# A change to a kernel

A Trainium2 kernel in Tile for eight cores. Each change is traced through the code before it is run; then its result is given, and at the end why.

## The reference

~~~python
import numpy as np
import jax
import jax.numpy as jnp
def _softmax(x, axis=-1):
    return jax.nn.softmax(x, axis=axis)
def _gelu(x):
    return jax.nn.gelu(x, approximate=True)
def _silu(x):
    return jax.nn.silu(x)
def _sigmoid(x):
    return jax.nn.sigmoid(x)
def _layernorm(x, axis=-1, eps=1e-05):
    m = jnp.mean(x, axis=axis, keepdims=True)
    v = jnp.var(x, axis=axis, keepdims=True)
    return (x - m) / jnp.sqrt(v + eps)
def _scatter_add(tgt, idx, src, axis=0):
    return tgt.at[idx].add(src)
def _segment_sum(src, seg, n):
    return jax.ops.segment_sum(src, seg, n)
kernel_name = 'mk_recurrent_d1_jaxref_r8_259761'
def setup_float32(seed: int=0):
    np.random.seed(seed)
    _w = jnp.asarray
    def _L0_attn_setup():
        import jax, jax.numpy as jnp
        import numpy as np
        HID = 256
        H = 16
        KVH = 8
        D = HID // H
        WIN = 128
        KEEP = 0.33
        HOPS = 2
        ALPHA = 0.7
        NEG = -10000.0
        def _build_tls_mask(x):
            B, S, _ = x.shape
            norm = jnp.linalg.norm(x, axis=-1)
            mean = jnp.mean(x, axis=1, keepdims=True)
            mnorm = jnp.linalg.norm(mean, axis=-1)
            div = -jnp.sum(x * mean, axis=-1) / (norm * mnorm + 1e-06)
            score = ALPHA * norm + (1.0 - ALPHA) * div
            k = max(1, int(KEEP * S))
            _, idx = jax.lax.top_k(score, k)
            lm = jnp.zeros((B, S), bool).at[jnp.arange(B)[:, None], idx].set(True)
            for _ in range(HOPS):
                lm = lm | jnp.pad(lm[:, :-1], ((0, 0), (1, 0))) | jnp.pad(lm[:, 1:], ((0, 0), (0, 1)))
            i = jnp.arange(S)[:, None]
            j = jnp.arange(S)[None, :]
            causal = j <= i
            local = i - j < WIN
            mask = causal & (local | lm[:, None, :])
            return mask[:, None]
        key = jax.random.key(0)
        ks = jax.random.split(key, 5)
        B, S = (2, 256)
        s = 0.02
        return {'hidden_states': jax.random.normal(ks[0], (B, S, HID), jnp.float32), 'Wq': jax.random.normal(ks[1], (HID, HID), jnp.float32) * s, 'Wk': jax.random.normal(ks[2], (HID, KVH * D), jnp.float32) * s, 'Wv': jax.random.normal(ks[3], (HID, KVH * D), jnp.float32) * s, 'Wo': jax.random.normal(ks[4], (HID, HID), jnp.float32) * s}
    _L0_attn_in = _L0_attn_setup()
    def _L0_ffn_setup():
        import jax, jax.numpy as jnp
        import numpy as np
        D_MODEL = 256
        D_FF = 1024
        def absmean_quant(w):
            scale = jnp.mean(jnp.abs(w))
            mask = (jnp.abs(w) >= scale * 0.7).astype(w.dtype)
            return jnp.sign(w) * mask
        key = jax.random.key(0)
        k_x, k_w1, k_w2 = jax.random.split(key, 3)
        x = jax.random.normal(k_x, (4, 512, D_MODEL), dtype=jnp.float32)
        w1 = jax.random.normal(k_w1, (D_FF, D_MODEL), dtype=jnp.float32)
        b1 = jnp.zeros((D_FF,), dtype=jnp.float32)
        w2 = jax.random.normal(k_w2, (D_MODEL, D_FF), dtype=jnp.float32)
        b2 = jnp.zeros((D_MODEL,), dtype=jnp.float32)
        return {'x': x, 'w1': w1, 'b1': b1, 'w2': w2, 'b2': b2}
    _L0_ffn_in = _L0_ffn_setup()
    _d = {'L0_attn_hidden_states': _L0_attn_in['hidden_states'], 'L0_attn_Wq': _L0_attn_in['Wq'], 'L0_attn_Wk': _L0_attn_in['Wk'], 'L0_attn_Wv': _L0_attn_in['Wv'], 'L0_attn_Wo': _L0_attn_in['Wo'], 'L0_ffn_w1': _L0_ffn_in['w1'], 'L0_ffn_b1': _L0_ffn_in['b1'], 'L0_ffn_w2': _L0_ffn_in['w2'], 'L0_ffn_b2': _L0_ffn_in['b2']}
    _x0 = _d['L0_attn_hidden_states']
    _d['L0_attn_hidden_states'] = jax.random.normal(jax.random.fold_in(jax.random.key(0), 1), (4, 1024, 256), dtype=_x0.dtype)
    del _x0
    return _d
def reference_float32(L0_attn_hidden_states, L0_attn_Wq, L0_attn_Wk, L0_attn_Wv, L0_attn_Wo, L0_ffn_w1, L0_ffn_b1, L0_ffn_w2, L0_ffn_b2):
    def _L0_attn_ref(hidden_states, Wq, Wk, Wv, Wo):
        import jax, jax.numpy as jnp
        import numpy as np
        HID = 256
        H = 16
        KVH = 8
        D = HID // H
        WIN = 128
        KEEP = 0.33
        HOPS = 2
        ALPHA = 0.7
        NEG = -10000.0
        def _build_tls_mask(x):
            B, S, _ = x.shape
            norm = jnp.linalg.norm(x, axis=-1)
            mean = jnp.mean(x, axis=1, keepdims=True)
            mnorm = jnp.linalg.norm(mean, axis=-1)
            div = -jnp.sum(x * mean, axis=-1) / (norm * mnorm + 1e-06)
            score = ALPHA * norm + (1.0 - ALPHA) * div
            k = max(1, int(KEEP * S))
            _, idx = jax.lax.top_k(score, k)
            lm = jnp.zeros((B, S), bool).at[jnp.arange(B)[:, None], idx].set(True)
            for _ in range(HOPS):
                lm = lm | jnp.pad(lm[:, :-1], ((0, 0), (1, 0))) | jnp.pad(lm[:, 1:], ((0, 0), (0, 1)))
            i = jnp.arange(S)[:, None]
            j = jnp.arange(S)[None, :]
            causal = j <= i
            local = i - j < WIN
            mask = causal & (local | lm[:, None, :])
            return mask[:, None]
        B, S, _ = hidden_states.shape
        q = (hidden_states @ Wq).reshape(B, S, H, D).transpose(0, 2, 1, 3)
        k = (hidden_states @ Wk).reshape(B, S, KVH, D).transpose(0, 2, 1, 3)
        v = (hidden_states @ Wv).reshape(B, S, KVH, D).transpose(0, 2, 1, 3)
        k = jnp.repeat(k, H // KVH, axis=1)
        v = jnp.repeat(v, H // KVH, axis=1)
        mask = _build_tls_mask(hidden_states)
        scale = 1.0 / np.sqrt(D).astype(np.float32)
        scores = jnp.einsum('bhqd,bhkd->bhqk', q, k) * scale
        scores = scores + jnp.where(mask, jnp.float32(0.0), jnp.float32(NEG))
        probs = jax.nn.softmax(scores.astype(jnp.float32), axis=-1).astype(q.dtype)
        out = jnp.einsum('bhqk,bhkd->bhqd', probs, v)
        out = out.transpose(0, 2, 1, 3).reshape(B, S, HID)
        return out @ Wo
    def _L0_ffn_ref(x, w1, b1, w2, b2):
        import jax, jax.numpy as jnp
        import numpy as np
        D_MODEL = 256
        D_FF = 1024
        def absmean_quant(w):
            scale = jnp.mean(jnp.abs(w))
            mask = (jnp.abs(w) >= scale * 0.7).astype(w.dtype)
            return jnp.sign(w) * mask
        w1_q = absmean_quant(w1)
        w2_q = absmean_quant(w2)
        h = jnp.einsum('bsd,fd->bsf', x, w1_q) + b1
        h = jax.nn.gelu(h, approximate=False)
        out = jnp.einsum('bsf,df->bsd', h, w2_q) + b2
        return out
    x = L0_attn_hidden_states
    xn = _layernorm(x, axis=-1)
    s = _L0_attn_ref(xn, L0_attn_Wq, L0_attn_Wk, L0_attn_Wv, L0_attn_Wo)
    g = _silu(_L0_ffn_ref(xn, L0_ffn_w1, L0_ffn_b1, L0_ffn_w2, L0_ffn_b2))
    x = x + s * g
    return x
_drawn_inputs = setup_float32
def setup_float32(seed=0):
    import zlib
    import numpy as np
    out = dict(_drawn_inputs(seed))
    spreads = {'L0_ffn_b1': (0.0, 0.8), 'L0_ffn_b2': (0.0, 0.8)}
    factors = {}
    for name, (base, spread) in spreads.items():
        noise = np.random.default_rng([zlib.crc32(name.encode()), seed]).standard_normal(out[name].shape)
        drawn = base * np.exp(spread * noise) if base else spread * noise
        out[name] = jnp.asarray(drawn.astype(out[name].dtype))
    for name, factor in factors.items():
        out[name] = (out[name] * factor).astype(out[name].dtype)
    return out
def setup_inputs():
    return {k: jnp.asarray(v).astype(jnp.bfloat16) for k, v in setup_float32(0).items()}
def reference(**inputs):
    out = reference_float32(**{k: v.astype(jnp.float32) for k, v in inputs.items()})
    return jax.tree.map(lambda v: v.astype(jnp.bfloat16), out)
~~~

## The kernel

This version passes the check below.

~~~python
import numpy as np
import concourse.bass as bass
import concourse.tile as tile
from concourse import mybir
BF = mybir.dt.bfloat16
F32 = mybir.dt.float32
I32 = mybir.dt.int32
U16 = mybir.dt.uint16
ALU = mybir.AluOpType
ACT = mybir.ActivationFunctionType
BF_NP = mybir.dt.np(BF)
ET = mybir.EngineType
def input_shard_spec():
    return {"L0_attn_hidden_states": (("core_a", "core_b"), None, None)}
def _const_tables():
    tok = (2 * np.arange(64)[None, :] + np.arange(2)[:, None]).reshape(128)
    q = np.arange(64)[None, :]
    masks = np.zeros((2, 128, 2, 64), np.float32)
    for par in range(2):
        diag = tok[:, None] <= (2 * q + par)
        masks[par, :, 0] = diag
        masks[par, :, 1] = ~diag
    i, j = tok[:, None], tok[None, :]
    cst = np.zeros((128, 4, 128), np.float32)
    cst[:, 0] = np.eye(128)
    cst[:, 1] = np.abs(i - j) <= 2
    cst[:, 2] = (j + 128 - i) <= 2
    cst[:, 3] = (i + 128 - j) <= 2
    return masks.astype(BF_NP), cst.astype(BF_NP), np.eye(128, dtype=np.float32)
def kernel(tc, ins, outs):
    nc = tc.nc
    x = ins["L0_attn_hidden_states"]
    Wq, Wk, Wv, Wo = (ins["L0_attn_" + n] for n in ("Wq", "Wk", "Wv", "Wo"))
    w1, b1, w2, b2 = (ins["L0_ffn_" + n] for n in ("w1", "b1", "w2", "b2"))
    out = outs[0]
    V, S, T, G, SY = nc.vector, nc.scalar, nc.tensor, nc.gpsimd, nc.sync
    masks_np, cst_np, eye_np = _const_tables()
    masks_d = nc.inline_tensor(masks_np, name="c_masks")
    cst_d = nc.inline_tensor(cst_np, name="c_cst")
    eye_d = nc.inline_tensor(eye_np, name="c_eye")
    pools = []
    def pool(p):
        pools.append(p)
        return p.__enter__()
    cp = pool(tc.sbuf_pool(name="const", bufs=1))
    wp = pool(tc.sbuf_pool(name="work", bufs=2))
    pp = pool(tc.sbuf_pool(name="probs", bufs=1))
    sc = pool(tc.psum_pool(name="psc", bufs=2))
    av = pool(tc.psum_pool(name="pav", bufs=2))
    ms = pool(tc.psum_pool(name="pms", bufs=2))
    man = tc.manual_schedule(engines={ET.Activation})
    man.__enter__()
    def ct(shape, dt, name):
        return cp.tile(shape, dt, name=name)
    xk = ct([128, 8, 256], BF, "xk")
    xv = x[0].rearrange("(a q h) d -> h q a d", a=8, h=2)
    SY.dma_start(out=xk[0:64, 0:2, :], in_=xv[0, :, 0:2, :])
    S.dma_start(out=xk[64:128, 0:2, :], in_=xv[1, :, 0:2, :])
    cst = ct([128, 4, 128], BF, "cst")
    SY.dma_start(out=cst[:], in_=cst_d[:])
    ident = cst[:, 0, :]
    wq = ct([128, 2, 256], BF, "wq")
    wk = ct([128, 2, 128], BF, "wk")
    wv = ct([128, 2, 128], BF, "wv")
    S.dma_start(out=wk[:], in_=Wk.rearrange("(c p) n -> p c n", p=128))
    SY.dma_start(out=wq[:], in_=Wq.rearrange("(c p) n -> p c n", p=128))
    par_pe = T.partition_id() % 2
    par_sy = SY.partition_id() % 2
    for t0, t1 in ((2, 4), (4, 8)):
        SY.dma_start(out=xk[0:64, t0:t1, :], in_=xv[0, :, t0:t1, :])
        S.dma_start(out=xk[64:128, t0:t1, :], in_=xv[1, :, t0:t1, :])
        if t0 == 2:
            S.dma_start(out=wv[:], in_=Wv.rearrange("(c p) n -> p c n", p=128))
    w1n = ct([128, 8, 256], BF, "w1n")
    w2n = ct([128, 2, 1024], BF, "w2n")
    SY.dma_start(out=w1n[:], in_=w1.rearrange("(c p) d -> p c d", p=128))
    msk = ct([128, 2, 64], BF, "msk")
    SY.dma_start(out=msk[:], in_=masks_d[bass.ds(par_sy, 1)].rearrange("o p a q -> (o p) a q"))
    eye = ct([128, 128], F32, "eye")
    SY.dma_start(out=eye[:], in_=eye_d[:])
    SY.dma_start(out=w2n[:], in_=w2.rearrange("(c p) f -> p c f", p=128))
    b1r = ct([1, 1024], BF, "b1r")
    b2r = ct([1, 256], BF, "b2r")
    SY.dma_start(out=b1r[:], in_=b1[:].unsqueeze(0))
    SY.dma_start(out=b2r[:], in_=b2[:].unsqueeze(0))
    WoP = ct([128, 2, 256], BF, "WoP")
    SY.dma_start(out=WoP[:], in_=Wo.rearrange("(s p) c -> p s c", p=128))
    xo = ct([128, 4, 256], BF, "xo")
    xov = x[0].rearrange("(t m h) d -> h m t d", t=4, h=2)
    SY.dma_start(out=xo[:], in_=xov[bass.ds(par_sy, 1)].rearrange("o m t d -> (o m) t d"))
    warm = ct([128, 1], F32, "warm")
    V.memset(warm[:], 1.0)
    S.activation(warm[:], warm[:], ACT.Sqrt)
    eps = ct([128, 1], F32, "eps")
    V.memset(eps[:], 1e-5)
    ones = ct([128, 128], BF, "ones")
    G.memset(ones[:], 1.0)
    onesf = ct([128, 128], F32, "onesf")
    G.memset(onesf[:], 1.0)
    orow = ct([1, 512], BF, "orow")
    G.memset(orow[:], 1.0)
    WkP = ct([128, 2, 2, 4, 32], BF, "WkP")
    WqP = ct([128, 2, 2, 2, 4, 32], BF, "WqP")
    G.memset(WkP[:], 0.0)
    V.memset(WqP[:], 0.0)
    for c in range(2):
        G.tensor_copy(WkP[:, c, :, :, 0:16], wk[:, c, :].rearrange("p (s j d) -> p s j d", s=2, j=4))
    for c in range(2):
        for s in range(2):
            G.tensor_copy(
                WqP[:, c, s, :, :, 0:16],
                wq[:, c, 128 * s : 128 * s + 128].rearrange("p (j e d) -> p e j d", j=4, e=2),
            )
    KT = [ct([128, 2, 256], BF, f"KT{t}") for t in range(4)]
    QT = [ct([128, 2, 2, 128], BF, f"QT{t}") for t in range(4)]
    Va = [ct([128, 2, 8, 17], BF, f"Va{t}") for t in range(4)]
    Vl = [ct([128, 2, 8, 17], BF, f"Vl{t}") for t in range(4)]
    xn = [ct([128, 2, 256], BF, f"xn{t}") for t in range(4)]
    xT = ct([128, 2, 4, 2, 2, 64], BF, "xT")
    mv = ct([128, 8, 2], F32, "mv")
    rs = ct([128, 8], F32, "rs")
    ve = ct([128, 8], F32, "ve")
    for t in range(4):
        G.memset(Va[t][:, :, :, 16:17], 1.0)
    def rsqrt(y, v, n, iters):
        iv = wp.tile([128, n], I32, name="nr_i", tag=f"nri{n}")
        a = wp.tile([128, n], F32, name="nr_a", tag=f"nra{n}")
        V.tensor_scalar(iv[:], v.bitcast(I32), 1, None, ALU.logical_shift_right)
        V.tensor_scalar(y.bitcast(I32), iv[:], -1.0, 1597463007.0, ALU.mult, ALU.add)
        for _ in range(iters):
            V.tensor_tensor(a[:], y, y, ALU.mult)
            V.scalar_tensor_tensor(a[:], a[:], -0.5, v, ALU.mult, ALU.mult)
            V.scalar_tensor_tensor(y, a[:], 1.5, y, ALU.add, ALU.mult)
    def stats(t):
        st = wp.tile([128, 2, 6], F32, name="st")
        for a in range(2):
            V.bn_stats(st[:, a, :], xk[:, 2 * t + a, :])
            V.bn_aggr(mv[:, 2 * t + a, :], st[:, a, :])
    def rstd0():
        sd = ct([128, 2], F32, "sd0")
        S.activation(sd[:], mv[:, 0:2, 1], ACT.Sqrt, bias=eps[:])
        V.reciprocal(rs[:, 0:2], sd[:])
        V.tensor_scalar(ve[:, 0:2], mv[:, 0:2, 1], 1e-5, None, ALU.add)
    def rstd123(t0, t1):
        sl = slice(2 * t0, 2 * t1)
        V.tensor_scalar(ve[:, sl], mv[:, sl, 1], 1e-5, None, ALU.add)
        rsqrt(rs[:, sl], ve[:, sl], 2 * (t1 - t0), 2)
    def norm(t):
        for a in range(2):
            k = 2 * t + a
            V.tensor_scalar(xn[t][:, a, :], xk[:, k, :], mv[:, k, 0:1], rs[:, k : k + 1], ALU.subtract, ALU.mult)
        pt = ms.tile([128, 2, 256], BF, name="pt", tag="ms")
        for a in range(2):
            for c in range(2):
                T.transpose(pt[:, c, 128 * a : 128 * a + 128], xn[t][:, a, 128 * c : 128 * c + 128], ident)
        V.tensor_copy(xT[:, :, t].rearrange("p c u h q -> p c (u h q)"), pt[:])
    def proj(t):
        pk = ms.tile([128, 2, 256], F32, name="pk", tag="ms")
        for s in range(2):
            for c in range(2):
                T.matmul(
                    pk[:, s, :], WkP[:, c, s].rearrange("p j d -> p (j d)"), xT[:, c, t].rearrange("p u h q -> p (u h q)"),
                    start=(c == 0), stop=(c == 1),
                )
        if t < 1:
            S.copy(KT[t][:], pk[:])
        else:
            V.tensor_copy(KT[t][:], pk[:])
        pq = ms.tile([128, 4, 128], F32, name="pq", tag="ms")
        for se in range(4):
            for c in range(2):
                T.matmul(
                    pq[:, se, :], WqP[:, c, se // 2, se % 2].rearrange("p j d -> p (j d)"),
                    xT[:, c, t, :, bass.ds(par_pe, 1), :].rearrange("p u o q -> p u (o q)"),
                    start=(c == 0), stop=(c == 1),
                )
        V.tensor_copy(QT[t][:].rearrange("p s e q -> p (s e) q"), pq[:])
    def projv(t):
        pv = ms.tile([128, 2, 128], F32, name="pv", tag="ms")
        for a in range(2):
            for c in range(2):
                T.matmul(pv[:, a, :], xT[:, c, t, a].rearrange("p h q -> p (h q)"), wv[:, c, :], start=(c == 0), stop=(c == 1))
        V.tensor_copy(Va[t][:, :, :, 0:16], pv[:].rearrange("p a (g d) -> p a g d", g=8))
    P = {}
    def unit(t, kb, half):
        n = 64 if kb == 2 * t + 1 else 128
        tk, a = kb // 2, kb % 2
        with tc.high_priority():
            ps = sc.tile([128, 2, 512], F32, name="ps", tag="sc")
            for s in range(2):
                for jl in range(2):
                    j = 2 * half + jl
                    T.matmul(
                        ps[:, jl, 2 * n * s : 2 * n * (s + 1)],
                        KT[tk][32 * j : 32 * j + 16, s, 128 * a : 128 * a + 128],
                        QT[t][32 * j : 32 * j + 16, s, :, 128 - n : 128],
                        start=True, stop=True,
                    )
            pr = pp.tile([128, 2, 2, 2, n], BF, name="P", tag=f"P{n}", bufs=24 if n == 128 else 6)
            S.activation(pr[:].rearrange("p j s e q -> p j (s e q)"), ps[:, :, 0 : 4 * n], ACT.Exp, scale=0.25)
        P[t, kb, half] = pr
    lm = ct([128, 8], F32, "lm")
    MK = ct([128, 8, 128], BF, "MK")
    def select_scores():
        pm = ms.tile([128, 2], F32, name="pm", tag="ms")
        for c in range(2):
            for kb in range(8):
                T.matmul(pm[:, c : c + 1], xn[kb // 2][:, kb % 2, 128 * c : 128 * c + 128], ones[:, 0:1], start=(kb == 0), stop=(kb == 7))
        mean = ct([128, 2], F32, "mean")
        V.tensor_scalar(mean[:], pm[:], 1.0 / 1024, None, ALU.mult)
        mhl = ct([128, 2, 2], BF, "mhl")
        V.tensor_copy(mhl[:, :, 0], mean[:])
        V.tensor_tensor(mhl[:, :, 1], mean[:], mhl[:, :, 0], ALU.subtract)
        sq = ct([128, 2], F32, "sq")
        V.tensor_tensor(sq[:], mean[:], mean[:], ALU.mult)
        pd = ms.tile([128, 9, 2], F32, name="pd", tag="ms")
        for kb in range(8):
            for c in range(2):
                T.matmul(pd[:, kb, :], xT[:, c, kb // 2, kb % 2].rearrange("p h q -> p (h q)"), mhl[:, c, :], start=(c == 0), stop=(c == 1))
        T.matmul(pd[:, 8, :], onesf[:], sq[:], start=True, stop=True)
        dot = ct([128, 9], F32, "dot")
        V.tensor_reduce(dot[:], pd[:], axis=mybir.AxisListType.X, op=ALU.add)
        v9 = ct([128, 9], F32, "v9")
        y9 = ct([128, 9], F32, "y9")
        V.tensor_copy(v9[:, 0:8], mv[:, :, 1])
        V.tensor_copy(v9[:, 8:9], dot[:, 8:9])
        V.tensor_scalar(v9[:], v9[:], 1e-30, None, ALU.max)
        rsqrt(y9[:], v9[:], 9, 3)
        V.tensor_tensor(y9[:], y9[:], v9[:], ALU.mult)
        a8 = ct([128, 8], F32, "a8")
        V.tensor_tensor(a8[:], rs[:], rs[:], ALU.mult)
        V.scalar_tensor_tensor(a8[:], a8[:], -0.5, ve[:], ALU.mult, ALU.mult)
        V.scalar_tensor_tensor(a8[:], a8[:], 1.5, rs[:], ALU.add, ALU.mult)
        nrm = ct([128, 8], F32, "nrm")
        V.scalar_tensor_tensor(nrm[:], y9[:, 0:8], 16.0, a8[:], ALU.mult, ALU.mult)
        den = ct([128, 8], F32, "den8")
        V.tensor_scalar(den[:], nrm[:], y9[:, 8:9], 1e-6, ALU.mult, ALU.add)
        V.reciprocal(den[:], den[:])
        V.scalar_tensor_tensor(den[:], den[:], -0.3, dot[:, 0:8], ALU.mult, ALU.mult)
        scr = ct([128, 8], F32, "scr")
        V.scalar_tensor_tensor(scr[:], nrm[:], 0.7, den[:], ALU.mult, ALU.add)
        return scr
    def select_rank(scr):
        row = ct([128, 1024], F32, "row")
        for h in range(2):
            pr = ms.tile([128, 512], F32, name="prw", tag="ms")
            for k in range(4):
                kb = 4 * h + k
                T.matmul(pr[:, 128 * k : 128 * k + 128], scr[:, kb : kb + 1].to_broadcast([128, 128]), eye[:], start=True, stop=True)
            V.tensor_copy(row[:, 512 * h : 512 * h + 512], pr[:])
        C = ct([128, 8, 1024], BF, "C")
        for ib in range(8):
            V.tensor_scalar(C[:, ib, :], row[:], scr[:, ib : ib + 1], None, ALU.is_lt)
        pk = ms.tile([128, 8], F32, name="prk", tag="ms")
        for jb in range(8):
            for ib in range(8):
                T.matmul(pk[:, jb : jb + 1], C[:, ib, 128 * jb : 128 * jb + 128], ones[:, 0:1], start=(ib == 0), stop=(ib == 7))
        l0 = ct([128, 10], BF, "l0")
        G.memset(l0[:], 0.0)
        V.tensor_scalar(l0[:, 1:9], pk[:], 336.5, None, ALU.is_lt)
        pl = ms.tile([128, 8], F32, name="pl", tag="ms")
        for k in range(3):
            T.matmul(pl[:], cst[:, (2, 1, 3)[k], :], l0[:, k : k + 8], start=(k == 0), stop=(k == 2))
        V.tensor_scalar(lm[:], pl[:], 0.5, None, ALU.is_gt)
        for kb in range(8):
            V.tensor_scalar(MK[:, kb, 64:128], msk[:, 1, :], lm[:, kb : kb + 1], None, ALU.max)
        for kb in range(7):
            G.tensor_scalar(
                Vl[kb // 2][:, kb % 2].rearrange("p g d -> p (g d)"), Va[kb // 2][:, kb % 2].rearrange("p g d -> p (g d)"),
                lm[:, kb : kb + 1], 1.0, ALU.mult, ALU.mult,
            )
    def mask(t, kb, half):
        pr = P[t, kb, half]
        v = pr[:].rearrange("p j s e q -> p (j s e) q")
        if kb == 2 * t:
            m = MK[:, kb : kb + 1, :].to_broadcast([128, 8, 128])
        elif kb == 2 * t + 1:
            m = MK[:, 0:1, 0:64].to_broadcast([128, 8, 64])
        elif kb == 2 * t - 1:
            v, m = v[:, :, 0:64], MK[:, kb : kb + 1, 64:128].to_broadcast([128, 8, 64])
        else:
            return
        eng = G if half and t < 3 else V
        eng.tensor_tensor(v, v, m, ALU.mult)
    O = {}
    def attn_kb(t, kb, half):
        fresh = t not in O
        if fresh:
            O[t] = av.tile([128, 16, 17], F32, name="O", tag="O")
        o = O[t]
        tk, a = kb // 2, kb % 2
        pr = P[t, kb, half]
        if kb == 2 * t:
            parts = [(0, 128, 0, Va)]
        elif kb == 2 * t + 1:
            parts = [(64, 128, 0, Va)]
        elif kb == 2 * t - 1:
            parts = [(0, 64, 0, Va), (64, 128, 64, Vl)]
        else:
            parts = [(0, 128, 0, Vl)]
        for s in range(2):
            for jl in range(2):
                for e in range(2):
                    for q0, q1, p0, vv in parts:
                        j = 2 * half + jl
                        T.matmul(
                            o[q0:q1, 8 * s + 2 * j + e, :], pr[:, jl, s, e, p0 : p0 + q1 - q0], vv[tk][:, a, 4 * s + j, :],
                            start=fresh, stop=True, skip_group_check=True,
                        )
                        fresh = False
    def attn_out(t):
        o = O[t]
        R = wp.tile([128, 16], F32, name="R")
        V.reciprocal(R[:], o[:, :, 16])
        On = wp.tile([128, 16, 16], BF, name="On")
        V.tensor_tensor(On[:], o[:, :, 0:16], R[:].unsqueeze(2).to_broadcast([128, 16, 16]), ALU.mult)
        pt = ms.tile([128, 2, 128], BF, name="pot", tag="ms")
        for c in range(2):
            T.transpose(pt[:, c, :], On[:, 8 * c : 8 * c + 8, :].rearrange("p h d -> p (h d)"), ident)
        OT = wp.tile([128, 2, 128], BF, name="OT")
        V.tensor_copy(OT[:], pt[:])
        po = ms.tile([128, 256], F32, name="po", tag="ms")
        for c in range(2):
            T.matmul(po[:], OT[:, c, :], WoP[:, c, :], start=(c == 0), stop=(c == 1))
        return po
    w1T = ct([128, 2, 1024], BF, "w1T")
    w2T = ct([128, 8, 256], BF, "w2T")
    hT = ct([128, 8, 512], BF, "hT")
    Gt = [ct([128, 256], F32, f"G{t}") for t in range(4)]
    def quant(w, n):
        wf = w[:].rearrange("p a b -> p (a b)")
        ab = wp.tile([128, 2048], BF, name="ab", bufs=1)
        V.tensor_scalar(ab[:].bitcast(U16), wf.bitcast(U16), 0x7FFF, None, ALU.bitwise_and)
        ps = ms.tile([128, 1], F32, name="psum_abs", tag="ms")
        for k in range(16):
            T.matmul(ps[:], ab[:, 128 * k : 128 * k + 128], ones[:, 0:1], start=(k == 0), stop=(k == 15))
        sm = ct([128, 1], F32, f"abs{n}")
        V.tensor_copy(sm[:], ps[:])
        pth = ms.tile([128, 1], F32, name="pth", tag="ms")
        T.matmul(pth[:], onesf[:], sm[:], start=True, stop=True)
        th = ct([128, 2], F32, f"th{n}")
        V.tensor_scalar(th[:, 0:1], pth[:], 0.7 / 262144.0, None, ALU.mult)
        V.tensor_scalar(th[:, 1:2], pth[:], -0.7 / 262144.0, None, ALU.mult)
        wa = wp.tile([128, 2048], BF, name="wa", bufs=1)
        wb = wp.tile([128, 2048], BF, name="wb", bufs=1)
        q = ct([128, 2048], BF, f"wq{n}")
        V.tensor_scalar(wa[:], wf, th[:, 0:1], -1.0, ALU.is_ge, ALU.add)
        V.tensor_scalar(wb[:], wf, th[:, 1:2], None, ALU.is_gt)
        for k in range(2):
            sl = slice(1024 * k, 1024 * k + 1024)
            G.tensor_tensor(q[:, sl], wa[:, sl], wb[:, sl], ALU.add)
        return q
    def w1_transpose(q1):
        for h in range(2):
            for c in range(2):
                pt = ms.tile([128, 512], BF, name="pw", tag="ms")
                for k in range(4):
                    fc = 4 * h + k
                    T.transpose(pt[:, 128 * k : 128 * k + 128], q1[:, 256 * fc + 128 * c : 256 * fc + 128 * c + 128], ident)
                V.tensor_copy(w1T[:, c, 512 * h : 512 * h + 512], pt[:])
    def w2_transpose(q2):
        for h in range(4):
            pt = ms.tile([128, 2, 256], BF, name="pw", tag="ms")
            for k in range(2):
                fc = 2 * h + k
                for c in range(2):
                    T.transpose(pt[:, k, 128 * c : 128 * c + 128], q2[:, 1024 * c + 128 * fc : 1024 * c + 128 * fc + 128], ident)
            V.tensor_copy(w2T[:, 2 * h : 2 * h + 2, :], pt[:])
    def ffn1():
        for g in range(4):
            ps = sc.tile([128, 2, 512], F32, name="ps", tag="sc")
            for k in range(2):
                fc = 2 * g + k
                T.matmul(ps[:, k, :], b1r[:, 128 * fc : 128 * fc + 128], orow[:], start=True, stop=False)
            for k in range(2):
                fc = 2 * g + k
                for c in range(2):
                    T.matmul(
                        ps[:, k, :], w1T[:, c, 128 * fc : 128 * fc + 128],
                        xT[:, c, :, :, bass.ds(par_pe, 1), :].rearrange("p t u o q -> p (t u) (o q)"), start=False, stop=(c == 1),
                    )
            S.activation(hT[:, 2 * g : 2 * g + 2, :], ps[:], ACT.Gelu)
    def ffn2(t):
        py = ms.tile([128, 256], F32, name="py", tag="ms")
        T.matmul(py[:], orow[:, 0:128], b2r[:], start=True, stop=False)
        for fc in range(8):
            T.matmul(py[:], hT[:, fc, 128 * t : 128 * t + 128], w2T[:, fc, :], start=False, stop=(fc == 7))
        th = wp.tile([128, 256], F32, name="thy")
        S.activation(th[:], py[:], ACT.Tanh, scale=0.5)
        V.scalar_tensor_tensor(Gt[t][:], th[:], 1.0, py[:], ALU.add, ALU.mult)
    send = [ct([128, 256], BF, f"send{t}") for t in range(4)]
    every = [ct([128, 8, 256], BF, f"every{t}") for t in range(4)]
    ov = out.rearrange("b (t m h) d -> t m b (h d)", t=4, h=2)
    def finish(t, po):
        z = wp.tile([128, 256], F32, name="z")
        V.scalar_tensor_tensor(z[:], po[:], 0.5, Gt[t][:], ALU.mult, ALU.mult)
        V.tensor_tensor(send[t][:], z[:], xo[:, t, :], ALU.add)
        with tc.collective(replica_groups=[list(range(8))], shared_outs=[every[t][:]], sems=1) as cc:
            (recv,) = cc.sems
            inc = cc.remote_dma_broadcast_einops(every[t][:], send[t][:], remote_sem=recv, repeat="R p f -> S p R f")
            cc.wait_inc(recv, inc, acquire=[every[t][:]])
        SY.dma_start(out=ov[t], in_=every[t][:].rearrange("p (b h) d -> p b (h d)", h=2))
    def units(t):
        ks = [2 * t, 2 * t + 1] + ([2 * t - 1] if t else []) + list(range(0, 2 * t - 1))
        return [(t, kb, half) for kb in ks for half in range(2)]
    stats(0)
    rstd0()
    norm(0)
    proj(0)
    for u in units(0):
        unit(*u)
    stats(1)
    rstd123(1, 2)
    norm(1)
    proj(1)
    u1 = units(1)
    for u in u1[:6]:
        unit(*u)
    stats(2)
    stats(3)
    rstd123(2, 4)
    norm(2)
    proj(2)
    for u in u1[6:]:
        unit(*u)
    V.tensor_copy(MK[:, :, 0:64], msk[:, 0:1, :].to_broadcast([128, 8, 64]))
    norm(3)
    q1 = quant(w1n, 1)
    u2 = units(2)
    for u in u2[:6]:
        unit(*u)
    scr = select_scores()
    w1_transpose(q1)
    proj(3)
    for t in range(4):
        projv(t)
    ffn1()
    select_rank(scr)
    for u in u2[6:]:
        unit(*u)
    q2 = quant(w2n, 2)
    w2_transpose(q2)
    u3 = units(3)
    def attention(t, us):
        for u in us:
            mask(*u)
        for u in sorted(us, key=lambda u: u[1]):
            attn_kb(*u)
    attention(0, units(0))
    for u in u3[:6]:
        unit(*u)
    ffn2(0)
    finish(0, attn_out(0))
    attention(1, u1)
    ffn2(1)
    finish(1, attn_out(1))
    for u in u3[6:10]:
        unit(*u)
    ffn2(2)
    ffn2(3)
    attention(2, u2)
    finish(2, attn_out(2))
    for u in u3[10:]:
        unit(*u)
    for u in u3:
        mask(*u)
    for u in u3[6:] + u3[:6]:
        attn_kb(*u)
    finish(3, attn_out(3))
    man.__exit__(None, None, None)
    for p in reversed(pools):
        p.__exit__(None, None, None)
~~~

## The check

Each version is built for the chip and then run in the instruction-level simulator with its race detector on. The run must end, and the outputs must be finite and agree with the reference within bounds. A version can fail by a data race, a semaphore race, a deadlock, NaN or inf, wrong values, a read of memory that it has not written, or a refusal by the build. The simulator fills memory that was never written with NaN and refuses most reads of bytes that still belong to an earlier tile. Tile gives a tile its slot at its first write; tiles of one tag take their slots in the order in which the code first writes them, while other ready work may be reordered; a deadlock over slots is found when the kernel is built.

## Change 1, to the kernel above

~~~diff
--- before.py
+++ after.py
@@ -26,7 +26,10 @@
     cst[:, 1] = np.abs(i - j) <= 2
     cst[:, 2] = (j + 128 - i) <= 2
     cst[:, 3] = (i + 128 - j) <= 2
-    return masks.astype(BF_NP), cst.astype(BF_NP), np.eye(128, dtype=np.float32)
+    eye = np.zeros((128, 132), np.float32)
+    eye[:, :128] = np.eye(128)
+    eye[:, 128:] = (np.arange(128)[:, None] % 64) // 16 == np.arange(4)[None, :]
+    return masks.astype(BF_NP), cst.astype(BF_NP), eye
 def kernel(tc, ins, outs):
     nc = tc.nc
     x = ins["L0_attn_hidden_states"]
@@ -56,71 +59,72 @@
     xv = x[0].rearrange("(a q h) d -> h q a d", a=8, h=2)
     SY.dma_start(out=xk[0:64, 0:2, :], in_=xv[0, :, 0:2, :])
     S.dma_start(out=xk[64:128, 0:2, :], in_=xv[1, :, 0:2, :])
-    cst = ct([128, 4, 128], BF, "cst")
-    SY.dma_start(out=cst[:], in_=cst_d[:])
-    ident = cst[:, 0, :]
     wq = ct([128, 2, 256], BF, "wq")
     wk = ct([128, 2, 128], BF, "wk")
     wv = ct([128, 2, 128], BF, "wv")
     S.dma_start(out=wk[:], in_=Wk.rearrange("(c p) n -> p c n", p=128))
     SY.dma_start(out=wq[:], in_=Wq.rearrange("(c p) n -> p c n", p=128))
+    eps = ct([128, 1], F32, "eps")
+    V.memset(eps[:], 1e-5)
+    warm = ct([128, 1], F32, "warm")
+    S.activation(warm[:], eps[:], ACT.Ln)
+    eye = ct([128, 132], F32, "eye")
+    cst = ct([128, 4, 128], BF, "cst")
+    SY.dma_start(out=cst[:], in_=cst_d[:])
+    SY.dma_start(out=eye[:], in_=eye_d[:])
+    ident = cst[:, 0, :]
     par_pe = T.partition_id() % 2
     par_sy = SY.partition_id() % 2
     for t0, t1 in ((2, 4), (4, 8)):
-        SY.dma_start(out=xk[0:64, t0:t1, :], in_=xv[0, :, t0:t1, :])
-        S.dma_start(out=xk[64:128, t0:t1, :], in_=xv[1, :, t0:t1, :])
-        if t0 == 2:
-            S.dma_start(out=wv[:], in_=Wv.rearrange("(c p) n -> p c n", p=128))
-    w1n = ct([128, 8, 256], BF, "w1n")
-    w2n = ct([128, 2, 1024], BF, "w2n")
-    SY.dma_start(out=w1n[:], in_=w1.rearrange("(c p) d -> p c d", p=128))
+        for h in range(2):
+            SY.dma_start(out=xk[64 * h : 64 * h + 64, t0:t1, :], in_=xv[h, :, t0:t1, :])
+    SY.dma_start(out=wv[:], in_=Wv.rearrange("(c p) n -> p c n", p=128))
+    w1r = ct([128, 2, 1024], BF, "w1r")
+    w2r = ct([128, 8, 256], BF, "w2r")
+    SY.dma_start_transpose(out=w1r[:], in_=w1[:, :])
     msk = ct([128, 2, 64], BF, "msk")
     SY.dma_start(out=msk[:], in_=masks_d[bass.ds(par_sy, 1)].rearrange("o p a q -> (o p) a q"))
-    eye = ct([128, 128], F32, "eye")
-    SY.dma_start(out=eye[:], in_=eye_d[:])
-    SY.dma_start(out=w2n[:], in_=w2.rearrange("(c p) f -> p c f", p=128))
-    b1r = ct([1, 1024], BF, "b1r")
+    SY.dma_start_transpose(out=w2r[:], in_=w2[:, :])
+    b1r = ct([8, 128], BF, "b1r")
     b2r = ct([1, 256], BF, "b2r")
-    SY.dma_start(out=b1r[:], in_=b1[:].unsqueeze(0))
+    SY.dma_start(out=b1r[:], in_=b1.rearrange("(c p) -> c p", p=128))
     SY.dma_start(out=b2r[:], in_=b2[:].unsqueeze(0))
     WoP = ct([128, 2, 256], BF, "WoP")
     SY.dma_start(out=WoP[:], in_=Wo.rearrange("(s p) c -> p s c", p=128))
     xo = ct([128, 4, 256], BF, "xo")
     xov = x[0].rearrange("(t m h) d -> h m t d", t=4, h=2)
     SY.dma_start(out=xo[:], in_=xov[bass.ds(par_sy, 1)].rearrange("o m t d -> (o m) t d"))
-    warm = ct([128, 1], F32, "warm")
-    V.memset(warm[:], 1.0)
-    S.activation(warm[:], warm[:], ACT.Sqrt)
-    eps = ct([128, 1], F32, "eps")
-    V.memset(eps[:], 1e-5)
     ones = ct([128, 128], BF, "ones")
     G.memset(ones[:], 1.0)
     onesf = ct([128, 128], F32, "onesf")
     G.memset(onesf[:], 1.0)
-    orow = ct([1, 512], BF, "orow")
-    G.memset(orow[:], 1.0)
-    WkP = ct([128, 2, 2, 4, 32], BF, "WkP")
-    WqP = ct([128, 2, 2, 2, 4, 32], BF, "WqP")
-    G.memset(WkP[:], 0.0)
-    V.memset(WqP[:], 0.0)
+    zb = ct([128, 512], BF, "zb")
+    V.memset(zb[:], 0.0)
+    pz = ms.tile([128, 512], F32, name="pz", tag="ms")
+    for k in range(9):
+        T.matmul(pz[:], zb[:, 0:128], zb[:], start=True, stop=True)
+    wkp = ct([128, 2, 2, 2, 32], BF, "wkp")
+    wqp = ct([128, 2, 2, 2, 2, 2, 16], BF, "wqp")
     for c in range(2):
-        G.tensor_copy(WkP[:, c, :, :, 0:16], wk[:, c, :].rearrange("p (s j d) -> p s j d", s=2, j=4))
+        G.tensor_copy(wkp[:, c], wk[:, c, :].rearrange("p (w u x) -> p u w x", w=2, u=2))
     for c in range(2):
-        for s in range(2):
-            G.tensor_copy(
-                WqP[:, c, s, :, :, 0:16],
-                wq[:, c, 128 * s : 128 * s + 128].rearrange("p (j e d) -> p e j d", j=4, e=2),
-            )
-    KT = [ct([128, 2, 256], BF, f"KT{t}") for t in range(4)]
-    QT = [ct([128, 2, 2, 128], BF, f"QT{t}") for t in range(4)]
-    Va = [ct([128, 2, 8, 17], BF, f"Va{t}") for t in range(4)]
-    Vl = [ct([128, 2, 8, 17], BF, f"Vl{t}") for t in range(4)]
+        for e in range(2):
+            for u in range(2):
+                G.tensor_copy(
+                    wqp[:, c, e, u],
+                    wq[:, c, :].rearrange("p (w u v e d) -> p e u w v d", w=2, u=2, v=2, e=2)[:, e, u],
+                )
+    KT = [ct([128, 256], BF, f"KT{t}") for t in range(4)]
+    QP = [ct([128, 4, 2, 128], BF, f"QP{t}") for t in range(4)]
+    Va = [ct([128, 2, 8, 32], BF, f"Va{t}") for t in range(4)]
+    Vl = [ct([128, 2, 8, 32], BF, f"Vl{t}") for t in range(4)]
     xn = [ct([128, 2, 256], BF, f"xn{t}") for t in range(4)]
     xT = ct([128, 2, 4, 2, 2, 64], BF, "xT")
     mv = ct([128, 8, 2], F32, "mv")
     rs = ct([128, 8], F32, "rs")
     ve = ct([128, 8], F32, "ve")
     for t in range(4):
+        G.memset(Va[t][:], 0.0)
         G.memset(Va[t][:, :, :, 16:17], 1.0)
     def rsqrt(y, v, n, iters):
         iv = wp.tile([128, n], I32, name="nr_i", tag=f"nri{n}")
@@ -136,15 +140,11 @@
         for a in range(2):
             V.bn_stats(st[:, a, :], xk[:, 2 * t + a, :])
             V.bn_aggr(mv[:, 2 * t + a, :], st[:, a, :])
-    def rstd0():
-        sd = ct([128, 2], F32, "sd0")
-        S.activation(sd[:], mv[:, 0:2, 1], ACT.Sqrt, bias=eps[:])
-        V.reciprocal(rs[:, 0:2], sd[:])
-        V.tensor_scalar(ve[:, 0:2], mv[:, 0:2, 1], 1e-5, None, ALU.add)
-    def rstd123(t0, t1):
+    def rstd(t0, t1):
         sl = slice(2 * t0, 2 * t1)
-        V.tensor_scalar(ve[:, sl], mv[:, sl, 1], 1e-5, None, ALU.add)
-        rsqrt(rs[:, sl], ve[:, sl], 2 * (t1 - t0), 2)
+        ln = ct([128, 2 * (t1 - t0)], F32, f"ln{t0}")
+        S.activation(ln[:], mv[:, sl, 1], ACT.Ln, bias=eps[:])
+        S.activation(rs[:, sl], ln[:], ACT.Exp, scale=-0.5)
     def norm(t):
         for a in range(2):
             k = 2 * t + a
@@ -155,26 +155,29 @@
                 T.transpose(pt[:, c, 128 * a : 128 * a + 128], xn[t][:, a, 128 * c : 128 * c + 128], ident)
         V.tensor_copy(xT[:, :, t].rearrange("p c u h q -> p c (u h q)"), pt[:])
     def proj(t):
-        pk = ms.tile([128, 2, 256], F32, name="pk", tag="ms")
-        for s in range(2):
+        pk = ms.tile([128, 256], F32, name="pk", tag="ms")
+        for c in range(2):
+            T.matmul(
+                pk[:], wkp[:, c].rearrange("p u w x -> p (u w x)"), xT[:, c, t].rearrange("p u h q -> p (u h q)"),
+                start=(c == 0), stop=(c == 1),
+            )
+        pq = ms.tile([128, 2, 128], F32, name="pq", tag="ms")
+        for e in range(2):
             for c in range(2):
                 T.matmul(
-                    pk[:, s, :], WkP[:, c, s].rearrange("p j d -> p (j d)"), xT[:, c, t].rearrange("p u h q -> p (u h q)"),
+                    pq[:, e, :], wqp[:, c, e].rearrange("p u w v d -> p (u w v d)"),
+                    xT[:, c, t, :, bass.ds(par_pe, 1), :].rearrange("p u o q -> p u (o q)"),
                     start=(c == 0), stop=(c == 1),
                 )
         if t < 1:
             S.copy(KT[t][:], pk[:])
         else:
             V.tensor_copy(KT[t][:], pk[:])
-        pq = ms.tile([128, 4, 128], F32, name="pq", tag="ms")
-        for se in range(4):
-            for c in range(2):
-                T.matmul(
-                    pq[:, se, :], WqP[:, c, se // 2, se % 2].rearrange("p j d -> p (j d)"),
-                    xT[:, c, t, :, bass.ds(par_pe, 1), :].rearrange("p u o q -> p u (o q)"),
-                    start=(c == 0), stop=(c == 1),
-                )
-        V.tensor_copy(QT[t][:].rearrange("p s e q -> p (s e) q"), pq[:])
+        qs = wp.tile([128, 256], BF, name="qs")
+        V.tensor_copy(qs[:], pq[:].rearrange("p e q -> p (e q)"))
+        for r in range(4):
+            eng = G if t and r >= 2 else V
+            eng.tensor_scalar(QP[t][:, r].rearrange("p e q -> p (e q)"), qs[:], eye[:, 128 + r : 129 + r], 1.0, ALU.mult, ALU.mult)
     def projv(t):
         pv = ms.tile([128, 2, 128], F32, name="pv", tag="ms")
         for a in range(2):
@@ -182,23 +185,20 @@
                 T.matmul(pv[:, a, :], xT[:, c, t, a].rearrange("p h q -> p (h q)"), wv[:, c, :], start=(c == 0), stop=(c == 1))
         V.tensor_copy(Va[t][:, :, :, 0:16], pv[:].rearrange("p a (g d) -> p a g d", g=8))
     P = {}
-    def unit(t, kb, half):
-        n = 64 if kb == 2 * t + 1 else 128
+    def unit(t, kb, w):
         tk, a = kb // 2, kb % 2
         with tc.high_priority():
             ps = sc.tile([128, 2, 512], F32, name="ps", tag="sc")
-            for s in range(2):
-                for jl in range(2):
-                    j = 2 * half + jl
-                    T.matmul(
-                        ps[:, jl, 2 * n * s : 2 * n * (s + 1)],
-                        KT[tk][32 * j : 32 * j + 16, s, 128 * a : 128 * a + 128],
-                        QT[t][32 * j : 32 * j + 16, s, :, 128 - n : 128],
-                        start=True, stop=True,
-                    )
-            pr = pp.tile([128, 2, 2, 2, n], BF, name="P", tag=f"P{n}", bufs=24 if n == 128 else 6)
-            S.activation(pr[:].rearrange("p j s e q -> p j (s e q)"), ps[:, :, 0 : 4 * n], ACT.Exp, scale=0.25)
-        P[t, kb, half] = pr
+            for u in range(2):
+                rows = slice(64 * u, 64 * u + 64)
+                if kb == 2 * t + 1:
+                    rhs = QP[t][rows, :, :, 64:128].rearrange("p r e q -> p (r e) q")
+                else:
+                    rhs = QP[t][rows, 2 * w : 2 * w + 2].rearrange("p r e q -> p (r e q)")
+                T.matmul(ps[:, u, :], KT[tk][rows, 128 * a : 128 * a + 128], rhs, start=True, stop=True)
+            pr = pp.tile([128, 2, 512], BF, name="P", tag="P", bufs=30)
+            S.activation(pr[:], ps[:], ACT.Exp, scale=0.25)
+        P[t, kb, w] = pr
     lm = ct([128, 8], F32, "lm")
     MK = ct([128, 8, 128], BF, "MK")
     def select_scores():
@@ -246,7 +246,7 @@
             pr = ms.tile([128, 512], F32, name="prw", tag="ms")
             for k in range(4):
                 kb = 4 * h + k
-                T.matmul(pr[:, 128 * k : 128 * k + 128], scr[:, kb : kb + 1].to_broadcast([128, 128]), eye[:], start=True, stop=True)
+                T.matmul(pr[:, 128 * k : 128 * k + 128], scr[:, kb : kb + 1].to_broadcast([128, 128]), eye[:, 0:128], start=True, stop=True)
             V.tensor_copy(row[:, 512 * h : 512 * h + 512], pr[:])
         C = ct([128, 8, 1024], BF, "C")
         for ib in range(8):
@@ -269,64 +269,83 @@
                 Vl[kb // 2][:, kb % 2].rearrange("p g d -> p (g d)"), Va[kb // 2][:, kb % 2].rearrange("p g d -> p (g d)"),
                 lm[:, kb : kb + 1], 1.0, ALU.mult, ALU.mult,
             )
-    def mask(t, kb, half):
-        pr = P[t, kb, half]
-        v = pr[:].rearrange("p j s e q -> p (j s e) q")
+    def mask(t, kb, w):
+        pr = P[t, kb, w]
+        v = pr[:].rearrange("p u (x q) -> p (u x) q", q=64 if kb == 2 * t + 1 else 128)
         if kb == 2 * t:
             m = MK[:, kb : kb + 1, :].to_broadcast([128, 8, 128])
         elif kb == 2 * t + 1:
-            m = MK[:, 0:1, 0:64].to_broadcast([128, 8, 64])
+            m = MK[:, 0:1, 0:64].to_broadcast([128, 16, 64])
         elif kb == 2 * t - 1:
             v, m = v[:, :, 0:64], MK[:, kb : kb + 1, 64:128].to_broadcast([128, 8, 64])
         else:
             return
-        eng = G if half and t < 3 else V
+        eng = G if w and t < 3 else V
         eng.tensor_tensor(v, v, m, ALU.mult)
     O = {}
-    def attn_kb(t, kb, half):
-        fresh = t not in O
-        if fresh:
-            O[t] = av.tile([128, 16, 17], F32, name="O", tag="O")
+    fresh = {}
+    def attn_kb(t, kb, w):
+        if t not in O:
+            O[t] = av.tile([128, 2, 2, 128], F32, name="O", tag="O")
+            fresh[t] = [True] * 4
         o = O[t]
         tk, a = kb // 2, kb % 2
-        pr = P[t, kb, half]
-        if kb == 2 * t:
-            parts = [(0, 128, 0, Va)]
-        elif kb == 2 * t + 1:
-            parts = [(64, 128, 0, Va)]
-        elif kb == 2 * t - 1:
-            parts = [(0, 64, 0, Va), (64, 128, 64, Vl)]
+        pr = P[t, kb, w]
+        if kb == 2 * t + 1:
+            prv = pr[:].rearrange("p u (w v e q) -> p w u v e q", w=2, v=2, e=2)
+            ws, parts = (0, 1), [(64, 128, 0, Va)]
         else:
-            parts = [(0, 128, 0, Vl)]
-        for s in range(2):
-            for jl in range(2):
-                for e in range(2):
-                    for q0, q1, p0, vv in parts:
-                        j = 2 * half + jl
+            prv = pr[:].rearrange("p u (w v e q) -> p w u v e q", w=1, v=2, e=2)
+            ws = (w,)
+            if kb == 2 * t:
+                parts = [(0, 128, 0, Va)]
+            elif kb == 2 * t - 1:
+                parts = [(0, 64, 0, Va), (64, 128, 64, Vl)]
+            else:
+                parts = [(0, 128, 0, Vl)]
+        for iw, ww in enumerate(ws):
+            for q0, q1, p0, vv in parts:
+                for u in range(2):
+                    for v in range(2):
+                        cg = 2 * u + v
                         T.matmul(
-                            o[q0:q1, 8 * s + 2 * j + e, :], pr[:, jl, s, e, p0 : p0 + q1 - q0], vv[tk][:, a, 4 * s + j, :],
-                            start=fresh, stop=True, skip_group_check=True,
+                            o[32 * cg : 32 * cg + 32, ww, :, q0:q1], vv[tk][:, a, 4 * ww + cg, :],
+                            prv[:, iw, u, v, :, p0 : p0 + q1 - q0],
+                            start=fresh[t][cg], stop=True, skip_group_check=True, tile_position=(0, 32 * cg),
                         )
-                        fresh = False
+                        fresh[t][cg] = False
     def attn_out(t):
         o = O[t]
-        R = wp.tile([128, 16], F32, name="R")
-        V.reciprocal(R[:], o[:, :, 16])
-        On = wp.tile([128, 16, 16], BF, name="On")
-        V.tensor_tensor(On[:], o[:, :, 0:16], R[:].unsqueeze(2).to_broadcast([128, 16, 16]), ALU.mult)
-        pt = ms.tile([128, 2, 128], BF, name="pot", tag="ms")
-        for c in range(2):
-            T.transpose(pt[:, c, :], On[:, 8 * c : 8 * c + 8, :].rearrange("p h d -> p (h d)"), ident)
+        ob = wp.tile([128, 2, 2, 128], BF, name="ob")
+        for w in range(2):
+            V.tensor_copy(ob[:, w], o[:, w])
+        pt = ms.tile([128, 2, 2, 4, 32], BF, name="pnt", tag="ms")
+        for w in range(2):
+            for e in range(2):
+                T.transpose(pt[:, w, e].rearrange("p g d -> p (g d)"), ob[:, w, e, :], ident)
+        R = wp.tile([128, 2, 2, 4], F32, name="R")
+        V.reciprocal(R[:], pt[:, :, :, :, 16])
+        On = wp.tile([128, 2, 4, 2, 16], BF, name="On")
+        pt2 = ms.tile([128, 2, 128], BF, name="pot", tag="ms")
+        for w in range(2):
+            V.tensor_tensor(
+                On[:, w], pt[:, w, :, :, 0:16].rearrange("p e g d -> p g e d"),
+                R[:, w].rearrange("p e g -> p g e").unsqueeze(3).to_broadcast([128, 4, 2, 16]), ALU.mult,
+            )
+            T.transpose(pt2[:, w, :], On[:, w].rearrange("p g e d -> p (g e d)"), ident)
         OT = wp.tile([128, 2, 128], BF, name="OT")
-        V.tensor_copy(OT[:], pt[:])
+        V.tensor_copy(OT[:], pt2[:])
         po = ms.tile([128, 256], F32, name="po", tag="ms")
         for c in range(2):
             T.matmul(po[:], OT[:, c, :], WoP[:, c, :], start=(c == 0), stop=(c == 1))
         return po
-    w1T = ct([128, 2, 1024], BF, "w1T")
-    w2T = ct([128, 8, 256], BF, "w2T")
     hT = ct([128, 8, 512], BF, "hT")
     Gt = [ct([128, 256], F32, f"G{t}") for t in range(4)]
+    b1T = ct([128, 8], F32, "b1T")
+    def bias1():
+        pb = ms.tile([128, 8], BF, name="pb", tag="ms")
+        T.transpose(pb[:], b1r[:], cst[0:8, 0, 0:8])
+        V.tensor_copy(b1T[:], pb[:])
     def quant(w, n):
         wf = w[:].rearrange("p a b -> p (a b)")
         ab = wp.tile([128, 2048], BF, name="ab", bufs=1)
@@ -343,48 +362,30 @@
         V.tensor_scalar(th[:, 1:2], pth[:], -0.7 / 262144.0, None, ALU.mult)
         wa = wp.tile([128, 2048], BF, name="wa", bufs=1)
         wb = wp.tile([128, 2048], BF, name="wb", bufs=1)
-        q = ct([128, 2048], BF, f"wq{n}")
+        q = ct(list(w.shape), BF, f"wq{n}")
         V.tensor_scalar(wa[:], wf, th[:, 0:1], -1.0, ALU.is_ge, ALU.add)
         V.tensor_scalar(wb[:], wf, th[:, 1:2], None, ALU.is_gt)
         for k in range(2):
             sl = slice(1024 * k, 1024 * k + 1024)
-            G.tensor_tensor(q[:, sl], wa[:, sl], wb[:, sl], ALU.add)
+            G.tensor_tensor(q[:].rearrange("p a b -> p (a b)")[:, sl], wa[:, sl], wb[:, sl], ALU.add)
         return q
-    def w1_transpose(q1):
-        for h in range(2):
-            for c in range(2):
-                pt = ms.tile([128, 512], BF, name="pw", tag="ms")
-                for k in range(4):
-                    fc = 4 * h + k
-                    T.transpose(pt[:, 128 * k : 128 * k + 128], q1[:, 256 * fc + 128 * c : 256 * fc + 128 * c + 128], ident)
-                V.tensor_copy(w1T[:, c, 512 * h : 512 * h + 512], pt[:])
-    def w2_transpose(q2):
-        for h in range(4):
-            pt = ms.tile([128, 2, 256], BF, name="pw", tag="ms")
-            for k in range(2):
-                fc = 2 * h + k
-                for c in range(2):
-                    T.transpose(pt[:, k, 128 * c : 128 * c + 128], q2[:, 1024 * c + 128 * fc : 1024 * c + 128 * fc + 128], ident)
-            V.tensor_copy(w2T[:, 2 * h : 2 * h + 2, :], pt[:])
-    def ffn1():
+    def ffn1(w1T):
         for g in range(4):
             ps = sc.tile([128, 2, 512], F32, name="ps", tag="sc")
-            for k in range(2):
-                fc = 2 * g + k
-                T.matmul(ps[:, k, :], b1r[:, 128 * fc : 128 * fc + 128], orow[:], start=True, stop=False)
             for k in range(2):
                 fc = 2 * g + k
                 for c in range(2):
                     T.matmul(
                         ps[:, k, :], w1T[:, c, 128 * fc : 128 * fc + 128],
-                        xT[:, c, :, :, bass.ds(par_pe, 1), :].rearrange("p t u o q -> p (t u) (o q)"), start=False, stop=(c == 1),
+                        xT[:, c, :, :, bass.ds(par_pe, 1), :].rearrange("p t u o q -> p (t u) (o q)"), start=(c == 0), stop=(c == 1),
                     )
-            S.activation(hT[:, 2 * g : 2 * g + 2, :], ps[:], ACT.Gelu)
+            for k in range(2):
+                S.activation(hT[:, 2 * g + k, :], ps[:, k, :], ACT.Gelu, bias=b1T[:, 2 * g + k : 2 * g + k + 1])
     def ffn2(t):
         py = ms.tile([128, 256], F32, name="py", tag="ms")
-        T.matmul(py[:], orow[:, 0:128], b2r[:], start=True, stop=False)
+        T.matmul(py[:], ones[0:1, :], b2r[:], start=True, stop=False)
         for fc in range(8):
-            T.matmul(py[:], hT[:, fc, 128 * t : 128 * t + 128], w2T[:, fc, :], start=False, stop=(fc == 7))
+            T.matmul(py[:], hT[:, fc, 128 * t : 128 * t + 128], q2[:, fc, :], start=False, stop=(fc == 7))
         th = wp.tile([128, 256], F32, name="thy")
         S.activation(th[:], py[:], ACT.Tanh, scale=0.5)
         V.scalar_tensor_tensor(Gt[t][:], th[:], 1.0, py[:], ALU.add, ALU.mult)
@@ -401,71 +402,64 @@
             cc.wait_inc(recv, inc, acquire=[every[t][:]])
         SY.dma_start(out=ov[t], in_=every[t][:].rearrange("p (b h) d -> p b (h d)", h=2))
     def units(t):
-        ks = [2 * t, 2 * t + 1] + ([2 * t - 1] if t else []) + list(range(0, 2 * t - 1))
-        return [(t, kb, half) for kb in ks for half in range(2)]
-    stats(0)
-    rstd0()
-    norm(0)
-    proj(0)
-    for u in units(0):
-        unit(*u)
-    stats(1)
-    rstd123(1, 2)
-    norm(1)
-    proj(1)
-    u1 = units(1)
-    for u in u1[:6]:
-        unit(*u)
-    stats(2)
-    stats(3)
-    rstd123(2, 4)
-    norm(2)
-    proj(2)
-    for u in u1[6:]:
-        unit(*u)
-    V.tensor_copy(MK[:, :, 0:64], msk[:, 0:1, :].to_broadcast([128, 8, 64]))
-    norm(3)
-    q1 = quant(w1n, 1)
-    u2 = units(2)
-    for u in u2[:6]:
-        unit(*u)
-    scr = select_scores()
-    w1_transpose(q1)
-    proj(3)
-    for t in range(4):
-        projv(t)
-    ffn1()
-    select_rank(scr)
-    for u in u2[6:]:
-        unit(*u)
-    q2 = quant(w2n, 2)
-    w2_transpose(q2)
-    u3 = units(3)
+        us = [(t, 2 * t, 0), (t, 2 * t, 1), (t, 2 * t + 1, 0)]
+        return us + [(t, kb, w) for kb in range(2 * t - 1, -1, -1) for w in range(2)]
     def attention(t, us):
         for u in us:
             mask(*u)
-        for u in sorted(us, key=lambda u: u[1]):
+        for u in us:
             attn_kb(*u)
-    attention(0, units(0))
-    for u in u3[:6]:
+    with tc.high_priority():
+        stats(0)
+        rstd(0, 1)
+        norm(0)
+        proj(0)
+    stats(1)
+    stats(2)
+    stats(3)
+    u0, u1, u2, u3 = (units(t) for t in range(4))
+    for u in u0:
+        unit(*u)
+    rstd(1, 4)
+    norm(1)
+    proj(1)
+    norm(2)
+    norm(3)
+    for u in u1:
+        unit(*u)
+    proj(2)
+    q1 = quant(w1r, 1)
+    bias1()
+    for u in u2[:4]:
+        unit(*u)
+    V.tensor_scalar(ve[:], mv[:, :, 1], 1e-5, None, ALU.add)
+    scr = select_scores()
+    proj(3)
+    ffn1(q1)
+    for u in u2[4:]:
+        unit(*u)
+    select_rank(scr)
+    V.tensor_copy(MK[:, :, 0:64], msk[:, 0:1, :].to_broadcast([128, 8, 64]))
+    for t in range(4):
+        projv(t)
+    q2 = quant(w2r, 2)
+    for u in u3[:5]:
         unit(*u)
     ffn2(0)
+    attention(0, u0)
     finish(0, attn_out(0))
     attention(1, u1)
     ffn2(1)
     finish(1, attn_out(1))
-    for u in u3[6:10]:
+    for u in u3[5:9]:
         unit(*u)
     ffn2(2)
     ffn2(3)
     attention(2, u2)
     finish(2, attn_out(2))
-    for u in u3[10:]:
-        unit(*u)
-    for u in u3:
-        mask(*u)
-    for u in u3[6:] + u3[:6]:
-        attn_kb(*u)
+    for u in u3[9:]:
+        unit(*u)
+    attention(3, u3)
     finish(3, attn_out(3))
     man.__exit__(None, None, None)
     for p in reversed(pools):
~~~

### Trace

1. The hunks in order.
- `_const_tables`: `eye` grows to 132 columns; columns 128 to 131 mark 16-row groups.
- Loads: reordered; `w1r`, `w2r` come by `dma_start_transpose`; `b1r` becomes [8,128]; `warm` uses Ln; `orow` goes; `zb` and a never-read `pz` (tag "ms") appear.
- `WkP/WqP` become packed `wkp/wqp`; `QT` becomes `QP`; `Va/Vl` widen from 17 to 32 columns, with `Va` memset to zero and column 16 to one.
- `rstd` uses Ln then Exp.
- `proj`: packed `wkp/wqp`; `unit`: 64-row contractions, `P` tag with 30 slots of 2 KiB.
- `mask`, `attn_kb`, `attn_out`: transposed `O` in four column groups.
- `bias1`, `quant`, `ffn1`, `ffn2`: weight transposes removed, bias moved into the activation.
- Main sequence: reordered, including `select_rank`, `projv`, `ffn1` and the `MK` copy.

2. Head layout. `wkp` rows are (u w x) with x = (v d), so row = 64u + 32w + 16v + d and kv head = 4w + 2u + v. `wqp` views wq as (w u v e d) and leaves p w v d per (e, u), with matching rows; q head = 2·kv + e. The mask column r tests `(p % 64) // 16 == r`, that is r = 2w + v. In `unit`, rows 64u to 64u+63 of `KT` against `QP[:, r]` leave exactly 16 nonzero rows, so each product is one head. The columns for u go to `ps[:, u, :]`, 512 fp32, one bank per row tile. Do the two row tiles share a bank? No: u=0 and u=1 write different 2 KiB banks.

3. Diagonal odd block, kb = 2t+1: rhs is r(4), e(2), q(64) = 512 columns, order (w v e q). `attn_kb` reads `"p u (w v e q) -> p w u v e q", w=2` and q0:q1 = 64:128. The mask view has 16 groups of 64. These agree.

4. Accumulation flags. `O` is [128,2,2,128] F32 = 2048 B, one bank. First unit (t,2t,0): for cg 0 to 3, start is True once on partitions 32cg to 32cg+31, which clears that quadrant's bits in the bank. The second unit (w=1) has start False on columns whose bits are clear, so it overwrites. Both cover all 128 queries. Later units add. The Trainium skill's PSUM page states that groups in different quadrants of one bank are independent under `first_mm`, and here there is one start per quadrant, so it holds. All four matmuls use row tile 0 with K = 128, so the different-row-tile collision does not arise.

5. `attn_out`: `ob` rows 32cg+d; transposes give `pt[:, w, e, g, d]`, 1024 B of bf16. Column 16 is the denominator. `On` is (g e d), q head = 8w + 2g + e, matching `WoP` slice w. Each tensor_tensor has one PSUM input, `pt`, with `R` in SBUF. Columns 17 to 31 come from zeros in `Va`, and `Vl` copies the full (g d) width, so none is unwritten there.

6. Slots. Units per t are 3, 7, 11, 15. Before attention(0): 3+7+11+5 = 26 of 30. The next four reach 30 first writes; the last six reuse slots of u0 and u1, whose attentions are earlier in the code. No cycle. In "ms", two slots: `proj` holds `pk` and `pq`, both written before their copies; in `attn_out`, `po` takes the slot of `pnt`, whose last read precedes it. `pz` has no reader and simply releases.

7. Space. Large const tiles sum to about 111 KB, P to 61,440 B, work to roughly 22 KB: about 195 KB against about 208 KiB. It fits.

8. New operands. `b1r` [8,128] with identity `cst[0:8,0,0:8]` gives `pb` [128,8] bf16, an even count, and `b1T` is F32 and used as a [128,1] bias. `ones[0:1, :]` replaces the row of ones. GpSimd work in `proj` reads `qs` and `eye`, both SBUF. The exact output layout of `dma_start_transpose` into three dimensions is not printed; `w1r` as [p, c, f] is what `ffn1` needs. The two transposes share the SY queue, one stream.

9. `rstd`: rs = exp(-0.5·ln(var+eps)). `norm(1..3)` follow `rstd(1, 4)`. `ve` is now written in full by `V.tensor_scalar(ve[:], mv[:, :, 1], ...)` just before `select_scores`, which reads it. `q2` is bound before `ffn2(0)`. `MK[:, :, 0:64]` is written after `select_rank` fills 64:128, and before any mask. These names are all supplied in time.

10. Who writes `Va` before `Vl` is derived from it? In the old sequence: `proj(3)`, the four `projv(t)`, `ffn1()`, then `select_rank(scr)`. In the new one: `ffn1(q1)`, the units `u2[4:]`, `select_rank(scr)`, the `MK` copy, and only then `for t in range(4): projv(t)`. Inside `select_rank`, for kb 0 to 6, GpSimd runs `Vl[kb // 2][:, kb % 2] = Va[kb // 2][:, kb % 2] * lm[:, kb]`. At that point in program order, the only writers of `Va` are `G.memset(Va[t][:], 0.0)` and the memset of column 16 to one. `projv`'s `V.tensor_copy(Va[t][:, :, :, 0:16], ...)` comes later.

11. Can reordering rescue it? Tile takes dependencies from the traced order: the GpSimd read precedes the `projv` write, so the write is held behind the read as write-after-read. Every schedule therefore computes `Vl` from the memset contents: columns 0 to 15 zero, column 16 equal to `lm`. No race and no unwritten read: the bytes are initialised and ordered.

12. Where it lands. First trip, t=0: kb 0 and 1 use `Va` only, which by attention time holds the real values, so tile 0 is right. Middle, t=1: kb=1 gives queries 64:128 from `Vl`, kb=0 takes all from `Vl`. Those matmuls add zero to the numerator and the selected probabilities to the denominator. Last, t=3: kb 0 to 4 entirely and half of kb 5 come from `Vl`. The contributions of distant selected tokens vanish while their weight stays in the divisor.

13. Size. Scores are small, so attention is near uniform; at token 1000, roughly 128 local tokens count fully and several hundred selected ones count in the denominator only. s shrinks and changes direction by a large fraction. The gate is large: ternary weights over 256 and 1024 terms give ffn outputs in the hundreds, multiplying s of order 0.01, so s·g is comparable to x. The error is of that order, far above bf16 rounding, and finite since denominators stay positive.

14. Weighing. Layout, PSUM flags, slots and space close on printed lines; the transposing DMA's layout remains unprinted. The certain fault is `select_rank(scr)` before `projv`, met on every schedule, with finite, ordered, initialised data. Forecast: the build and run should end, and output rows from query tile 1 on should differ from the reference.

Verdict before the run: it gives wrong values (chance of passing: 4 in 100).

### Result

The version gave wrong values.

~~~text
AssertionError: relative error 2.509245e-01 > 2e-2
assert 0.2509244547995127 < 0.02
~~~

## Trying a fix

Steps 10 to 12 of the trace found this fault. The relative error 2.509245e-01 against the bound 2e-2 fits `Vl` built before `projv` fills `Va`. A repair can put all four `projv(t)` ahead of `select_rank(scr)`.

~~~diff
--- before.py
+++ after.py
@@ -439,8 +439,8 @@
     for u in u2[4:]:
         unit(*u)
+    for t in range(4):
+        projv(t)
     select_rank(scr)
     V.tensor_copy(MK[:, :, 0:64], msk[:, 0:1, :].to_broadcast([128, 8, 64]))
-    for t in range(4):
-        projv(t)
     q2 = quant(w2r, 2)
     for u in u3[:5]:
~~~

Each `Vl` copy now follows the `projv` write of its `Va`, so the read waits for real values. Every `xT` tile and `wv` is supplied before that point. The four `pv` tiles only move within tag "ms", and each has its reader right behind it, so no space or slot cycle is added. The main remaining risk is a second fault hidden by the first, above all the layout from `dma_start_transpose`, which is not printed. Chance of passing: 86 in 100.

The patched version passed the check.

The run confirms that with `projv` above `select_rank(scr)` the outputs meet the bound; the patched version was not run on a chip. The patch cures the fault. It keeps every hunk of the change except the order of these two calls. No other printed copy is made before its source is filled. The layout of `dma_start_transpose` was tested only as part of the whole.

## Why change 1 failed

The deciding rule is Tile's, and the order is the code's: accesses are ordered as traced, so a copy traced before a write gets the older bytes, here from the `G.memset` calls. In the original kernel the four `projv(t)` stood ahead of `ffn1()` and `select_rank(scr)`, which protected the `Vl` lines. A chip would compute the same wrong values, since the program itself orders them so (not run).

The trace in hindsight. The forecast was right, by the right cause. Step 10 decided it, by asking who writes `Va` before `Vl` is derived; step 11 excluded a race and an unwritten read.

The unit counts 3, 7, 11, 15, the 26 and then 30 first writes, the 61,440 bytes of `P` and the total near 195 KB all recount.

Step 8 left the output layout of `dma_start_transpose` open, since it is not printed. The patched version keeps those loads, the packed heads and the accumulation flags, and it passes, so the simulator accepts them together; this settles nothing about the chip. The magnitude in step 13 was an estimate; the message gives a relative error of about 0.25, far above the bound, and does not show which rows carry it.

To carry over. When a change reorders calls that share tiles, list for each derived copy, such as `Vl` from `Va`, the last write traced before it. A new full memset of the source makes a too-early read finite, so no NaN or unwritten read reveals it, and only the comparison of values can.
